# Layer-norm statistics of the first phase: per-tile aggregation replaced by whole-row Vector arithmetic over the raw moment records

A Trainium2 kernel in raw Bass, reviewed for correctness before it was run.

## The reference

~~~python
import numpy as np
import jax
import jax.numpy as jnp
def _softmax(x, axis=-1):
    return jax.nn.softmax(x, axis=axis)
def _gelu(x):
    return jax.nn.gelu(x, approximate=True)
def _silu(x):
    return jax.nn.silu(x)
def _sigmoid(x):
    return jax.nn.sigmoid(x)
def _layernorm(x, axis=-1, eps=1e-05):
    m = jnp.mean(x, axis=axis, keepdims=True)
    v = jnp.var(x, axis=axis, keepdims=True)
    return (x - m) / jnp.sqrt(v + eps)
def _scatter_add(tgt, idx, src, axis=0):
    return tgt.at[idx].add(src)
def _segment_sum(src, seg, n):
    return jax.ops.segment_sum(src, seg, n)
kernel_name = 'mk_gnn_resnorm_d2_gnn_r32_39ccb6'
def setup_inputs(seed: int=0):
    np.random.seed(seed)
    _w = jnp.asarray
    def _rec_inputs():
        import jax
        import jax.numpy as jnp
        _gk = jax.random.key(seed)
        x = -0.000202 + 1 * jax.random.normal(jax.random.fold_in(_gk, 1), (50000, 128), jnp.float32)
        src = jax.random.randint(jax.random.fold_in(_gk, 2), (25000,), 0, 50000, jnp.int32)
        dst = jnp.minimum((50000 * jax.random.uniform(jax.random.fold_in(_gk, 3), (25000,)) ** 2.0).astype(jnp.int32), 49999)
        _o = jnp.argsort(dst, stable=True)
        src = src[_o]
        dst = dst[_o]
        edge_attr_64 = -9.77346e-05 + 0.999888 * jax.random.normal(jax.random.fold_in(_gk, 11), (25000, 64), jnp.float32)
        return (x, src, dst, edge_attr_64)
    x, src, dst, edge_attr_64 = _rec_inputs()
    def _L0_gnn_setup():
        import jax, jax.numpy as jnp
        import numpy as np
        N = 50000
        NE = 25000
        D = 128
        ED = 64
        H = 8
        HD = D // H
        key = jax.random.key(seed)
        ks = jax.random.split(key, 12)
        g = lambda k, shp: jax.random.normal(k, shp, jnp.float32) * 0.05
        return {'V': jax.random.normal(ks[0], (N, D), jnp.float32), 'E': jax.random.normal(ks[1], (NE, ED), jnp.float32), 'edge_index': jax.random.randint(ks[2], (2, NE), 0, N, jnp.int32), 'Wq': g(ks[3], (D, D)), 'bq': jnp.zeros((D,), jnp.float32), 'Wk': g(ks[4], (D, D)), 'bk': jnp.zeros((D,), jnp.float32), 'Wv': g(ks[5], (D, D)), 'bv': jnp.zeros((D,), jnp.float32), 'Wb': g(ks[6], (ED, 1)), 'bb': jnp.zeros((1,), jnp.float32), 'Wo': g(ks[7], (D, D)), 'bo': jnp.zeros((D,), jnp.float32)}
    _L0_gnn_all = _L0_gnn_setup()
    _L0_gnn_in = {k: v for k, v in _L0_gnn_all.items() if k in ('Wq', 'bq', 'Wk', 'bk', 'Wv', 'bv', 'Wb', 'bb', 'Wo', 'bo')}
    del _L0_gnn_all
    def _L1_gnn_setup():
        import jax, jax.numpy as jnp
        import numpy as np
        N_NODES = 50000
        N_EDGES = 25000
        D_IN = 128
        D_OUT = 128
        ALPHA = 0.2
        key = jax.random.key(seed)
        k1, k2, k3, k4 = jax.random.split(key, 4)
        x = jax.random.normal(k1, (N_NODES, D_IN), dtype=jnp.float32)
        W = jax.random.normal(k2, (D_IN, D_OUT), dtype=jnp.float32) * (1.414 / np.sqrt(D_IN))
        a = jax.random.normal(k3, (2 * D_OUT, 1), dtype=jnp.float32) * 0.1
        edge_index = jax.random.randint(k4, (2, N_EDGES), 0, N_NODES, dtype=jnp.int64)
        return {'x': x, 'W': W, 'a': a, 'edge_index': edge_index}
    _L1_gnn_all = _L1_gnn_setup()
    _L1_gnn_in = {k: v for k, v in _L1_gnn_all.items() if k in ('W', 'a')}
    del _L1_gnn_all
    return {'x': x, 'src': src, 'dst': dst, 'edge_attr_64': edge_attr_64, 'L0_gnn_Wq': _L0_gnn_in['Wq'], 'L0_gnn_bq': _L0_gnn_in['bq'], 'L0_gnn_Wk': _L0_gnn_in['Wk'], 'L0_gnn_bk': _L0_gnn_in['bk'], 'L0_gnn_Wv': _L0_gnn_in['Wv'], 'L0_gnn_bv': _L0_gnn_in['bv'], 'L0_gnn_Wb': _L0_gnn_in['Wb'], 'L0_gnn_bb': _L0_gnn_in['bb'], 'L0_gnn_Wo': _L0_gnn_in['Wo'], 'L0_gnn_bo': _L0_gnn_in['bo'], 'L1_gnn_W': _L1_gnn_in['W'], 'L1_gnn_a': _L1_gnn_in['a']}
def reference(x, src, dst, edge_attr_64, L0_gnn_Wq, L0_gnn_bq, L0_gnn_Wk, L0_gnn_bk, L0_gnn_Wv, L0_gnn_bv, L0_gnn_Wb, L0_gnn_bb, L0_gnn_Wo, L0_gnn_bo, L1_gnn_W, L1_gnn_a):
    import jax
    import jax.numpy as jnp
    def _L0_gnn_ref(V, E, edge_index, Wq, bq, Wk, bk, Wv, bv, Wb, bb, Wo, bo):
        import jax, jax.numpy as jnp
        import numpy as np
        N = 50000
        NE = 25000
        D = 128
        ED = 64
        H = 8
        HD = D // H
        src, dest = (edge_index[0], edge_index[1])
        Q = (V[src] @ Wq + bq).reshape(-1, H, HD)
        K = (V[dest] @ Wk + bk).reshape(-1, H, HD)
        Vv = (V[dest] @ Wv + bv).reshape(-1, H, HD)
        bias = E @ Wb + bb
        scores = jnp.einsum('ehd,ehd->eh', Q, K) / np.float32(np.sqrt(HD)) + bias
        m = jax.ops.segment_max(scores, dest, num_segments=N)
        ex = jnp.exp(scores - m[dest])
        den = jax.ops.segment_sum(ex, dest, num_segments=N)
        alpha = ex / den[dest]
        Hagg = jax.ops.segment_sum(alpha[..., None] * Vv, dest, num_segments=N)
        O = Hagg.reshape(N, H * HD) @ Wo + bo
        return O
    def _L1_gnn_ref(x, W, a, edge_index):
        import jax, jax.numpy as jnp
        import numpy as np
        N_NODES = 50000
        N_EDGES = 25000
        D_IN = 128
        D_OUT = 128
        ALPHA = 0.2
        h = x @ W
        src, dst = (edge_index[0], edge_index[1])
        a1 = a[:D_OUT, 0]
        a2 = a[D_OUT:, 0]
        s1 = h @ a1
        s2 = h @ a2
        e = jax.nn.leaky_relu(s1[src] + s2[dst], negative_slope=ALPHA)
        attention = jax.nn.softmax(e)
        msgs = attention[:, None] * h[src]
        output = jax.ops.segment_sum(msgs, dst, num_segments=N_NODES)
        return output
    edge_index = jnp.stack([src, dst])
    x = _layernorm(x + _L0_gnn_ref(x, edge_attr_64, edge_index, L0_gnn_Wq, L0_gnn_bq, L0_gnn_Wk, L0_gnn_bk, L0_gnn_Wv, L0_gnn_bv, L0_gnn_Wb, L0_gnn_bb, L0_gnn_Wo, L0_gnn_bo), axis=-1)
    x = _layernorm(x + _L1_gnn_ref(x, L1_gnn_W, L1_gnn_a, edge_index), axis=-1)
    return x
_drawn_inputs = setup_inputs
def setup_inputs(seed=0):
    import zlib
    import numpy as np
    out = dict(_drawn_inputs(seed))
    spreads = {'L0_gnn_bq': (0.0, 2.0),
     'L0_gnn_bk': (0.0, 2.0),
     'L0_gnn_bv': (0.0, 0.1),
     'L0_gnn_bo': (0.0, 0.1)}
    factors = {'edge_attr_64': 200.0,
     'L0_gnn_Wq': 200.0,
     'L0_gnn_Wk': 200.0,
     'L0_gnn_Wb': 200.0,
     'L1_gnn_W': 200.0,
     'L1_gnn_a': 200.0}
    for name, (base, spread) in spreads.items():
        noise = np.random.default_rng([zlib.crc32(name.encode()), seed]).standard_normal(out[name].shape)
        drawn = base * np.exp(spread * noise) if base else spread * noise
        out[name] = jnp.asarray(drawn.astype(out[name].dtype))
    for name, factor in factors.items():
        out[name] = (out[name] * factor).astype(out[name].dtype)
    return out
~~~

## The kernel before

This version passed the check below.

Parts that the change does not touch are left out, as marked.

~~~python
import concourse.bass as bass
from concourse import mybir
from contextlib import ExitStack
def gnn_kernel(nc, x, src, dst, edge_attr, Wq, bq, Wk, bk, Wv, bv, Wb, bb, Wo, bo, W1, a1, out):
    fp32 = mybir.dt.float32
    i32 = mybir.dt.int32
    bf16 = mybir.dt.bfloat16
    ALU = mybir.AluOpType
    ACT = mybir.ActivationFunctionType
    AX = mybir.AxisListType.X
    P = 128
    N, D = x.shape
    NE = src.shape[0]
    ED = edge_attr.shape[1]
    H = 8
    HD = D // H
    G = 4
    TILES = -(-NE // (P * G)) * G
    GROUPS = TILES // G
    EP = P * TILES
    LASTROW = NE - (P - 1) * TILES
    ROWS = N // P // (GROUPS - 1)
    MAIN = P * ROWS * (GROUPS - 1)
    REST = (N - MAIN) // ROWS
    assert REST * ROWS == N - MAIN and REST <= P and 0 < LASTROW <= TILES
    GW = G * D
    BW = ROWS * D
    DH = D + 1
    EPS = 1e-5
    BIG = 1e30
    SKIP = 1e5
    SLOPE = 0.2
    LEAD = 6
    DRAIN = 7
    XS, XD, XDT, YB, NI, NX, NO, SB, XI = 4, 8, 4, 4, 3, 3, 2, 7, 4
    FIX_ROWS = 7
    EB = 7
    assert GROUPS % EB == 0
    CAPS = ((0, 16), (16, 32), (32, 46), (46, GROUPS))
    FIX = GROUPS - 4
    def late(k):
        return k % 2 == 1
    LATE = [k for k in range(GROUPS) if late(k)]
    x1_all = nc.dram_tensor("x1_all", (N + EP, D), fp32).ap()
    x1d_rows = x1_all[N:N + EP, :]
    dst_pad = nc.dram_tensor("dst_pad", (EP + 2,), i32)
    src_t = nc.dram_tensor("src_t", (TILES * P,), fp32)
    def edge_group(a, g):
        return a.rearrange("(p t) d -> p (t d)", p=P)[:, g * GW:(g + 1) * GW]
    def node_chunk(a, k):
        if k == 0:
            return a[MAIN:N, :].rearrange("(p r) d -> p (r d)", r=ROWS)
        return a[0:MAIN, :].rearrange("(p k) d -> p (k d)", p=P)[:, (k - 1) * BW:k * BW]
    def parts(k):
# ... lines 55 to 57 left out
    with ExitStack() as ctx:
        def sb(name, shape, dt=fp32):
            return ctx.enter_context(nc.sbuf_tensor(name, shape, dt))
        def sem(name):
            return ctx.enter_context(nc.semaphore(name))
        def sems(name, ring):
            return [sem(f"{name}{u}") for u in range(ring)]
        psum = ctx.enter_context(nc.psum_tensor("psum", [P, 8 * 512], fp32))
# ... lines 66 to 99 left out
        v_dst = sb("v_dst", [P, D])
        eps_cols = sb("eps_cols", [P, 2])
        sentinel = sb("sentinel", [1, 96], i32)
        src_tab, dst_tab = sb("src_tab", [P, TILES], i32), sb("dst_tab", [P, TILES], i32)
        dst_raw, prev_raw = sb("dst_raw", [P, TILES + 2], i32), sb("prev_raw", [P, TILES + 2], i32)
        dst_f, prev_f = sb("dst_f", [P, TILES + 2]), early(TILES + 2)
        same_prev, same_next = sb("same_prev", [P, TILES]), sb("same_next", [P, TILES])
        first, first_last = sb("first", [P, TILES]), sb("first_last", [P, TILES])
        scrap = early(TILES)
        last_f = early(TILES)
        at_last = sb("at_last", [P, TILES], i32)
        carry_f = sb("carry_f", [P, 8])
        carry_idx = sb("carry_idx", [P, 3], i32)
        row_base = sb("row_base", [P, 1], i32)
        pen5 = sb("pen5", [P, GROUPS, H * (G + 1)], bf16)
        pen_pad = sb("pen_pad", [P, TILES])
        whole = sb("whole", [P, H])
        whole_row = sb("whole_row", [H, P])
        src_f, src_up, src_less = (sb(n, [P, TILES]) for n in ("src_f", "src_up", "src_less"))
        src_turn = early(2, P)
        ends_f, ends_prev = early(TILES), early(TILES)
        ends_diff = sb("ends_diff", [P, TILES + 1])
        diff_high, diff_low = sb("diff_high", [P, TILES + 1], bf16), sb("diff_low", [P, TILES + 1], bf16)
        thr = sb("thr", [P, 1])
        place_i = sb("place_i", [P, TILES], i32)
        place = sb("place", [P, TILES])
        src_b = sb("src_b", [P, SB, GW])
        reach = sb("reach", [P, 2, GW], bf16)
        match = sb("match", [P, G, TILES])
        found = sb("found", [P, 2, G])
        row_of = sb("row_of", [P, 2, 3, G])
        row_tab = sb("row_tab", [P, TILES], i32)
        xs = sb("xs", [P, XS, GW])
        xsT = sb("xsT", [P, 2, GW])
        yb = sb("yb", [P, YB, GW])
        node_in = sb("node_in", [P, NI, BW])
        node_out = sb("node_out", [P, NO, BW])
        NR = G + ROWS
        nst = sb("nst", [P, NR, 6])
        nmv = sb("nmv", [P, 2, NR, 2])
        logs = sb("logs", [P, NR + ROWS])
        rstd = sb("rstd", [P, 2, NR + ROWS])
        dev = sb("dev", [P, 2, ROWS])
        shift = sb("shift", [P, 2, NR])
        ratio = sb("ratio", [P, GROUPS, ROWS])
        edge_mul = early(G * ED)
        edge_bias = sb("edge_bias", [P, 4, G])
        z5 = sb("z5", [P, 2, H * (G + 1)])
        args = sb("args", [P, 2, H, G])
        e5 = sb("e5", [P, 2, H * (G + 1)])
        inv = sb("inv", [P, H, G])
        share = sb("share", [P, G * H])
        cap_part = sb("cap_part", [P, 2, 16 * H])
        caps = sb("caps", [P, 2, H, len(CAPS)])
        cap = sb("cap", [P, 2, H])
        max_row, sum_row = sb("max_row", [H, P + 1]), sb("sum_row", [H, P + 1])
        row_args = sb("row_args", [H, 2, P])
        row_w = sb("row_w", [H, P])
        fix_m = sb("fix_m", [P, H])
        fix_args = sb("fix_args", [P, 2, H])
        fix_s = sb("fix_s", [P, 4, H])
        xf, xfT, vf, hvf, hfT = (early(D) for _ in range(5))
        yf, x1f = sb("yf", [P, D]), sb("x1f", [P, D])
        fst, fmv, flog, frs = sb("fst", [P, 6]), sb("fmv", [P, 2]), sb("flog", [P, 1]), sb("frs", [P, 2])
        xd, xdT, qT, prodT, hv, hT = (ring(n, GW) for n in (XD, XDT, 1, 2, 2, 2))
        node_x1 = ring(NX, BW)
        edge_in = ring(2, EB * G * ED)
        run_max, run_sum = (ring(GROUPS, H * (G + 1)) for _ in range(2))
        cap_mul = phase1(2 * H * 16 * G)
        s_dst = sb("s_dst", [P, TILES])
        dots = sb("dots", [P, GW])
        x1d_in = sb("x1d_in", [P, XI, GW])
        logit, logit2, att = (sb(n, [P, TILES]) for n in ("logit", "logit2", "att"))
        max_p, max_all = sb("max_p", [P, 1]), sb("max_all", [1, 1])
# ... lines 174 to 197 left out
        slot_sum, sum_done, inv_done, share_done, hv_done = (
            sem("slot_sum"), sem("sum_done"), sem("inv_done"), sem("share_done"), sem("hv_done"))
        y_done, y_stats, var_done = sem("y_done"), sem("y_stats"), sem("var_done")
        log_done, rstd_done, shift_done = sem("log_done"), sem("rstd_done"), sem("shift_done")
        y_applied, x1_applied, out_applied = sem("y_applied"), sem("x1_applied"), sem("out_applied")
# ... lines 203 to 236 left out
        STEPS = GROUPS + DRAIN
        ON_TIME = [k for k in range(GROUPS) if not late(k)]
# ... lines 239 to 560 left out
        def _(act):
# ... lines 562 to 565 left out
            def scale_rows(to, rows, n, width, scales, biases):
                for r in range(width):
                    kind = dict(func=ACT.Copy) if biases is None else dict(func=ACT.Identity, bias=biases[0:n, r:r + 1])
                    last = fn(tile(to, r), tile(rows, r), scale=scales[0:n, r:r + 1], **kind)
                return last
            logs_taken = [0]
            for s in range(STEPS):
# ... lines 573 to 578 left out
                if edge(g):
# ... lines 580 to 582 left out
                    u = (s - 1) % 2
                    scale_rows(yb[:, g % YB, :], yb[:, g % YB, :], P, G, rstd[:, u, :], shift[:, u, :])\
                        .then_inc(y_applied, 1)
                g = s - 1
                if edge(g):
                    act.wait_ge(q_mm, g + 1)
                    wait(act, prod_done, g)
                    fn(qT[:, 0, :], bank[2], ACT.Identity, bias=bcol[:, 0:1]).then_inc(q_done, 1)
                k = s - 1
                if edge(k):
                    n, u = parts(k), (s - 1) % 2
                    act.wait_ge(shift_done, s)
                    if k >= NX:
                        act.wait_ge(x1_stored[k % NX], use(k - NX, NX) * 16)
                        wait(act, out_applied, out_no(k - NX + 1))
                    scale_rows(node_x1[0:n, k % NX, :], node_in[0:n, k % NI, :], n, ROWS,
                               rstd[:, u, G:NR], shift[:, u, G:NR]).then_inc(x1_applied, 1)
                g = s - 2
                if edge(g):
                    act.wait_ge(args_done, g + 1)
                    wait(act, sum_done, g)
                    fn(e5[:, :, :].rearrange("p k (h t) -> p k h t", t=G + 1)[:, :, :, 1:G + 1], args[:, :, :, :], ACT.Exp)\
                        .then_inc(exp_w, 1)
                k = s - 1
                if edge(k) and not late(k):
                    n, o = parts(k), out_no(k)
                    act.wait_ge(x1_applied, k + 1)
                    if o >= NO:
                        act.wait_ge(out_stored[o % NO], use(o - NO, NO) * 16)
                    scale_rows(node_out[0:n, o % NO, :], node_x1[0:n, k % NX, :], n, ROWS, ratio[:, k, :], None)\
                        .then_inc(out_applied, 1)
                if edge(s):
                    act.wait_ge(xT_done, s + 1)
                    wait(act, q_mm, s - 1)
                    fn(xsT[:, s % 2, :], bank[0], ACT.Copy).then_inc(xs_turned, 1)
                    wait(act, v_mm, s - XDT + 1)
                    fn(xdT[:, s % XDT, :], bank[1], ACT.Copy).then_inc(xd_turned, 1)
                if s == 1:
                    act.wait_ge(prep_pe, 3)
                    fn(src_turn[:, 0, :], bank[6][:, 0:P], ACT.Copy)
                    fn(src_turn[0:TILES - P, 1, :], bank[6][0:TILES - P, P:2 * P], ACT.Copy).then_inc(prep_act, 1)
                    fn(whole_row[:, :], bank[6][0:H, 2 * P:3 * P], ACT.Copy).then_inc(prep_act, 1)
                if s < GROUPS + 5:
                    act.wait_ge(var_done, s + 1)
                    wait(act, shift_done, s - 1)
                    wait(act, rstd_done, s)
                    wait(act, x1_applied, min(s - 1, GROUPS))
                    wait(act, y_applied, s - 6)
                    fn(logs[:, 0:NR], nmv[:, s % 2, :, 1], ACT.Ln, bias=eps_cols[:, 0:1])
                    fn(logs[:, NR:NR + ROWS], nmv[:, s % 2, G:NR, 1], ACT.Ln, bias=eps_cols[:, 1:2], scale=1.0 + EPS)\
                        .then_inc(log_done, 1)
                    logs_taken[0] += 1
                    act.wait_ge(log_done, logs_taken[0])
                    fn(dev[:, s % 2, :], logs[:, G:NR], ACT.Exp, scale=0.5)
                    fn(rstd[:, s % 2, :], logs[:, :], ACT.Exp, scale=-0.5).then_inc(rstd_done, 1)
                if s == GROUPS:
                    act.wait_ge(fix_pe, 1)
                    fn(xfT[:, :], bank[0][:, 0:P], ACT.Copy).then_inc(fix_act, 1)
                if s == GROUPS + 1:
                    act.wait_ge(fix_pe, 2)
                    fn(vf[:, :], bank[0][:, P:2 * P], ACT.Copy).then_inc(fix_act, 1)
                if s == GROUPS + 2:
                    act.wait_ge(fix_dve, 2)
                    fn(row_args[:, :, :], row_args[:, :, :], ACT.Exp).then_inc(fix_act, 1)
                if s == GROUPS + 3:
                    act.wait_ge(fix_dve, 5)
                    fn(fix_args[:, :, :], fix_args[:, :, :], ACT.Exp).then_inc(fix_act, 1)
                if s == GROUPS + 4:
                    act.wait_ge(fix_pe, 5)
                    fn(hfT[:, :], bank[4][:, 0:P], ACT.Copy).then_inc(fix_act, 1)
                    act.wait_ge(fix_dve, 7)
                    fn(flog[:, :], fmv[:, 1:2], ACT.Ln, bias=eps_cols[:, 0:1]).then_inc(log_done, 1)
                    logs_taken[0] += 1
                    act.wait_ge(log_done, logs_taken[0])
                    fn(frs[:, 0:1], flog[:, :], ACT.Exp, scale=-0.5).then_inc(fix_act, 1)
                    act.wait_ge(fix_dve, 8)
                    fn(x1f[:, :], yf[:, :], ACT.Identity, bias=frs[:, 1:2], scale=frs[:, 0:1]).then_inc(fix_act, 1)
            ring_done(act, out_stored, len(ON_TIME), 1)
            for s in range(GROUPS + 2):
                if edge(s):
                    act.wait_ge(x1_T, s + 1)
                    wait(act, h_mm, s - 1)
                    fn(xsT[:, s % 2, :], bank[2 + s % 2], ACT.Copy).then_inc(x1_turned, 1)
                g = s - 1
# ... lines 667 to 673 left out
                if s % 2 == 0 and 0 <= j < len(LATE):
                    act.wait_ge(late_loaded[j % NI], use(j, NI) * 16)
                    if j >= NO:
                        act.wait_ge(late_stored[j % NO], use(j - NO, NO) * 16)
                    scale_rows(node_out[:, j % NO, :], node_in[:, j % NI, :], P, ROWS, ratio[:, LATE[j], :], None)\
                        .then_inc(late_applied, 1)
            act.wait_ge(neg_ready, 1)
            fn(att[:, :], logit[:, :], ACT.Exp, bias=neg_max[:, :], accum_out=exp_sum[:, :]).then_inc(exp_done, 1)
            act.wait_ge(exp_done, 1)
            for s in range(GROUPS + 3):
                if edge(s):
                    wait(act, r_chain, (s - 1) * G)
                    for t in range(G):
                        i = s * G + t
                        last = fn(tile(xa[:, s % 2, :], t), h_res[:, i * DH:i * DH + D], ACT.Copy, scale=att[:, i:i + 1])
                    last.then_inc(xa_done, 1)
                g = s - 3
                if edge(g):
                    act.wait_ge(e_var, g + 1)
                    wait(act, e_shift, g - 1)
                    wait(act, e_applied, g - 1)
                    wait(act, e_rstd, g)
                    fn(logs[:, 0:G], nmv[:, g % 2, 0:G, 1], ACT.Ln, bias=eps_cols[:, 0:1]).then_inc(e_log, 1)
                    act.wait_ge(e_log, g + 1)
                    fn(rstd[:, g % 2, 0:G], logs[:, 0:G], ACT.Exp, scale=-0.5).then_inc(e_rstd, 1)
                    act.wait_ge(e_shift, g + 1)
                    if g >= YB:
                        act.wait_ge(e_scat[g % YB], use(g - YB, YB) * 16 * G)
                    scale_rows(yb[:, g % YB, :], bank[g % 4], P, G, rstd[:, g % 2, :], shift[:, g % 2, :])\
                        .then_inc(e_applied, 1)
            act.wait_ge(f_dve, 3)
            fn(flog[:, :], fmv[:, 1:2], ACT.Ln, bias=eps_cols[:, 0:1]).then_inc(f_act, 1)
            act.wait_ge(f_act, 1)
            fn(frs[:, 0:1], flog[:, :], ACT.Exp, scale=-0.5).then_inc(f_act, 1)
            act.wait_ge(f_dve, 4)
            fn(total[:, :], yf[:, :], ACT.Identity, bias=frs[:, 1:2], scale=frs[:, 0:1]).then_inc(f_act, 1)
        @block.vector
        def _(dve):
            v = nc.vector
            c = Chain(dve, chain)
            v.memset(ones[:, :], 1.0)
            v.memset(ones_bf[:, :], 1.0)
            v.memset(eps_cols[:, 0:1], EPS)
            v.memset(eps_cols[:, 1:2], EPS * EPS)
            v.memset(bias_parts[:, :, :], 0.0)
            v.memset(nmv[:, :, :, :], 1.0)
            v.memset(pen5[:, :, :], -BIG)
            v.memset(slot(z5[:, 1, :], 0), -BIG)
            v.memset(e5[:, :, :], 0.0)
            v.memset(max_row[:, 0:1], -BIG)
            v.memset(sum_row[:, 0:1], 0.0)
            v.memset(part[:, :], 0.0)
            v.memset(carryT[:, 0:1], 0.0)
            v.memset(ends_diff[:, TILES:TILES + 1], float(TILES))
            dve.wait_ge(consts_in, 16 * 13)
            v.tensor_copy(a_wide[:, :], a_col[:, 1:2].to_broadcast([P, P])).then_inc(prep_dve, 1)
            c.link(v.tensor_copy(bias_high[:, :, :], bias_rows[:, :, :]))
            v.tensor_copy(bias_parts[0:1, :, :], bias_high[0:1, :, :])
            c.link(v.tensor_tensor(bias_rest[:, :, :], bias_rows[:, :, :], bias_high[:, :, :], ALU.subtract))
            c.link(v.tensor_copy(bias_mid[:, :, :], bias_rest[:, :, :]))
            v.tensor_copy(bias_parts[32:33, :, :], bias_mid[32:33, :, :])
            v.tensor_tensor(bias_parts[64:65, :, :], bias_rest[64:65, :, :], bias_mid[64:65, :, :], ALU.subtract)
            dve.wait_ge(prep_pe, 2)
            v.tensor_copy(v_dst[:, :], bank[1][:, 0:D])
            v.tensor_copy(w1[:, D:DH], bank[1][:, D:DH]).then_inc(prep_dve, 1)
            dve.wait_ge(edges_in, 32)
            dve.wait_ge(lists_in, 96)
            dve.wait_ge(built, 4)
            c.link(v.tensor_copy(dst_f[:, :], dst_raw[:, :]))
            cur, prv, nxt = dst_f[:, 1:TILES + 1], dst_f[:, 0:TILES], dst_f[:, 2:TILES + 2]
            v.tensor_copy(src_f[:, :], src_tab[:, :])
            v.tensor_tensor(same_prev[:, :], cur, prv, ALU.is_equal)
            c.link(v.tensor_scalar(first[:, :], cur, dst_f[:, 0:1], None, ALU.is_equal))
            v.tensor_scalar(whole[:, :], first[:, TILES - 1:TILES].to_broadcast([P, H]), 1.0, BIG,
                            ALU.subtract, ALU.mult).then_inc(prep_dve, 1)
            c.link(v.memset(same_prev[:, 0:1], 0.0))
            pens = pen5[:, :, :].rearrange("p g (h t) -> p g h t", t=G + 1)
            for h in range(H):
                v.tensor_scalar(pens[:, :, h, 1:G + 1], same_prev[:, :].rearrange("p (g t) -> p g t", t=G), 1.0, BIG,
                                ALU.subtract, ALU.mult)
            def tables():
                v.tensor_copy(prev_f[:, :], prev_raw[:, :])
# ... lines 756 to 767 left out
                v.tensor_copy(carry_idx[:, 0:1], carry_f[:, 3:4])
                v.tensor_tensor(carry_f[:, 4:5], carry_f[:, 2:3], first[:, 0:1], ALU.subtract)
                v.tensor_tensor(scrap[:, :], prev_f[:, 1:TILES + 1], prev_f[:, 2:TILES + 2], ALU.not_equal)
                v.tensor_tensor(first_last[:, :], first[:, :], same_next[:, :], ALU.mult)
                v.scalar_tensor_tensor(last_f[:, :], same_next[:, :], SKIP, cur, ALU.mult, ALU.add)
                c.link(v.tensor_tensor(ends_f[:, :], cur, nxt, ALU.not_equal))
                v.tensor_scalar(carry_f[:, 5:6], carry_f[:, 4:5], 1.0, SKIP, ALU.add, ALU.mult)
                v.tensor_tensor(first_last[:, :], first[:, :], first_last[:, :], ALU.subtract)
                v.scalar_tensor_tensor(ends_prev[:, :], prev_f[:, 1:TILES + 1], 1.0, scrap[:, :], ALU.add, ALU.mult)
                v.scalar_tensor_tensor(ends_f[:, :], cur, 1.0, ends_f[:, :], ALU.add, ALU.mult)
# ... lines 778 to 780 left out
                v.tensor_tensor(carry_f[:, 7:8], carry_f[:, 0:1], carry_f[:, 1:2], ALU.add)
                c.link(v.tensor_tensor(ends_diff[:, 0:TILES], ends_f[:, :], ends_prev[:, :], ALU.subtract))
                v.memset(ends_diff[0:1, TILES:TILES + 1], 0.0)
                v.tensor_copy(carry_idx[:, 1:2], carry_f[:, 6:7])
                c.link(v.tensor_tensor(carry_f[:, 4:5], carry_f[:, 7:8], carry_f[:, 5:6], ALU.add))
                c.link(v.tensor_copy(diff_high[:, :], ends_diff[:, :]))
                v.tensor_tensor(diff_low[:, :], ends_diff[:, :], diff_high[:, :], ALU.subtract)
                c.link(v.tensor_copy(carry_idx[:, 2:3], carry_f[:, 4:5]))
            def attr_count(b):
                return sum(16 * (2 + (j * EB * G < LASTROW)) for j in range(b % 2, b + 1, 2))
            def per_head(a):
                return a.rearrange("p (t h) -> p h t", t=G)
            def reach_of(r):
                dve.wait_ge(src_in[r % SB], use(r, SB) * 16)
                wait(dve, rows_mm, r - 1)
                v.tensor_scalar(reach[:, r % 2, :], src_b[:, r % SB, :], thr[:, :], None, ALU.is_ge)\
                    .then_inc(reach_done, 1)
            def rows_at(r):
                u, cols = r % 2, slice(r * G, (r + 1) * G)
                dve.wait_ge(rows_mm, r + 1)
                wait(dve, found_done, r)
                pair = psum[:, 0:1024].rearrange("p (t w) -> p t w", t=G)
                v.tensor_tensor(row_of[:, u, 0, :], pair[:, :, TILES], src_less[:, cols], ALU.add)
                for t in range(G):
                    last = v.scalar_tensor_tensor(out=match[:, t, :], in0=pair[:, t, 0:TILES],
                                                  scalar=src_up[:, r * G + t:r * G + t + 1], op0=ALU.is_equal,
                                                  in1=place[:, :], op1=ALU.mult, accum_out=found[:, u, t:t + 1])
                last.then_inc(found_done, 1)
                dve.wait_ge(found_done, r + 1)
                c.link(v.tensor_tensor(row_of[:, u, 1, :], row_of[:, u, 0, :], found[:, u, :], ALU.add))
                c.link(v.scalar_tensor_tensor(row_of[:, u, 2, :], found[:, u, :], 0.0, row_of[:, u, 1, :],
                                              ALU.is_gt, ALU.mult))
                v.tensor_tensor(row_tab[:, cols], row_of[:, u, 2, :], src_f[:, cols], ALU.add).then_inc(row_done, 1)
            for s in range(STEPS):
                if 1 <= s <= GROUPS + 5:
                    k, u = s - 1, (s - 1) % 2
                    dve.wait_ge(rstd_done, s)
                    wait(dve, x1_applied, min(s - 2, GROUPS))
                    wait(dve, y_applied, s - 7)
                    if edge(k):
                        v.tensor_tensor(ratio[:, k, :], rstd[:, u, NR:NR + ROWS], dev[:, u, :], ALU.mult)
                    v.scalar_tensor_tensor(shift[:, u, :], nmv[:, u, :, 0], -1.0, rstd[:, u, 0:NR], ALU.mult, ALU.mult)\
                        .then_inc(shift_done, 1)
                g = s - 3
                if edge(g):
                    dve.wait_ge(exp_w, g + 1)
                    wait(dve, slot_sum, g)
                    v.tensor_tensor_scan(run_sum[:, g, :], e5[:, 0, :], e5[:, 1, :], 0.0, ALU.mult, ALU.add)\
                        .then_inc(sum_done, 1)
                g = s - 5
                if edge(g):
                    dve.wait_ge(o_mm, g + 1)
                    if g >= YB:
                        dve.wait_ge(x1d_stored[g % YB], use(g - YB, YB) * 16)
                    v.tensor_tensor(yb[:, g % YB, :], xd[:, g % XD, :], bank[6], ALU.add).then_inc(y_done, 1)
                g = s - 3
                if edge(g):
                    dve.wait_ge(sum_done, g + 1)
                    wait(dve, share_done, g)
                    v.reciprocal(inv[:, :, :], five(run_sum[:, g, :])[:, :, 1:G + 1]).then_inc(inv_done, 1)
                g = s - 2
                if edge(g):
                    dve.wait_ge(s_mm, g + 1)
                    dve.wait_ge(attr_sum, g + 1)
                    wait(dve, args_done, g)
                    v.scalar_tensor_tensor(five(z5[:, 1, :])[:, :, 1:G + 1], per_head(bank[4][:, 0:G * H]), bb_col[:, :],
                                           edge_bias[:, g % 4, :].unsqueeze(1).to_broadcast([P, H, G]),
                                           ALU.add, ALU.add).then_inc(score_done, 1)
                    wait(dve, max_done, g)
                    if g:
                        v.tensor_copy(slot(z5[:, 1, :], 0), slot(run_max[:, g - 1, :], G)).then_inc(slot_max, 1)
                g = s - 1
                if edge(g):
                    b = g // EB
                    if g % EB == 0:
                        dve.wait_ge(attr_in[b % 2], attr_count(b))
# ... lines 857 to 874 left out
                if edge(g):
                    dve.wait_ge(y_done, g + 1)
                    wait(dve, var_done, s)
                    for t in range(G):
                        last = v.bn_stats(nst[:, t, :], tile(yb[:, g % YB, :], t))
                    last.then_inc(y_stats, 1)
                g = s - 2
# ... lines 882 to 886 left out
                if edge(k):
                    n = parts(k)
                    rows = node_in[0:n, k % NI, :].rearrange("p (r d) -> p r d", r=ROWS)
                    dve.wait_ge(node_loaded[k % NI], use(k, NI) * 16)
                    v.tensor_tensor(rows, rows, bo_row[0:n, :].unsqueeze(1).to_broadcast([n, ROWS, D]), ALU.add)\
                        .then_inc(node_biased, 1)
                g = s - 2
                if edge(g):
                    dve.wait_ge(fall_done, g + 1)
                    wait(dve, exp_w, g)
                    v.tensor_tensor(args[:, :, :, :],
                                    z5[:, :, :].rearrange("p k (h t) -> p k h t", t=G + 1)[:, :, :, 1:G + 1],
                                    five(run_max[:, g, :])[:, :, 1:G + 1].unsqueeze(1).to_broadcast([P, 2, H, G]),
                                    ALU.subtract).then_inc(args_done, 1)
                g = s - 1
                if edge(g):
                    dve.wait_ge(q_done, g + 1)
                    dve.wait_ge(k_mm, g + 1)
                    wait(dve, s_mm, g - 1)
                    v.scalar_tensor_tensor(prodT[:, g % 2, :], bank[3], bcol[:, 1:2], qT[:, 0, :], ALU.add, ALU.mult)\
                        .then_inc(prod_done, 1)
                    dve.wait_ge(attr_mul, g + 1)
                    wait(dve, score_done, g - 3)
                    v.tensor_reduce(edge_bias[:, g % 4, :], edge_mul[:, :].rearrange("p (t e) -> p t e", t=G), AX,
                                    ALU.add).then_inc(attr_sum, 1)
                g = s - 3
                if edge(g):
                    dve.wait_ge(v_mm, g + 1)
                    dve.wait_ge(share_done, g + 1)
                    wait(dve, hv_T, g - 1)
                    v.tensor_tensor(hv[:, g % 2, :].rearrange("p (q c) -> p q c", c=HD),
                                    bank[5].rearrange("p (q c) -> p q c", c=HD),
                                    share[:, :].unsqueeze(2).to_broadcast([P, G * H, HD]), ALU.mult).then_inc(hv_done, 1)
                g = s - 2
                if edge(g):
                    wait(dve, sum_done, g)
                    if g:
                        v.tensor_copy(slot(e5[:, 1, :], 0), slot(run_sum[:, g - 1, :], G)).then_inc(slot_sum, 1)
                k = s
                if edge(k):
                    n = parts(k)
                    dve.wait_ge(node_biased, k + 1)
                    wait(dve, var_done, s)
                    for r in range(ROWS):
                        last = v.bn_stats(nst[0:n, G + r, :], tile(node_in[0:n, k % NI, :], r))
                    last.then_inc(node_stats, 1)
                if s < GROUPS + 5:
                    wait(dve, rstd_done, s - 1)
                    wait(dve, shift_done, s - 1)
                    if edge(s - 5):
                        dve.wait_ge(y_stats, s - 4)
                        for t in range(G):
                            last = v.bn_aggr(nmv[:, s % 2, t, :], nst[:, t, :])
                    if edge(k):
                        dve.wait_ge(node_stats, k + 1)
                        for r in range(ROWS):
                            last = v.bn_aggr(nmv[0:n, s % 2, G + r, :], nst[0:n, G + r, :])
                    last.then_inc(var_done, 1)
                for b, (lo, hi) in enumerate(CAPS):
                    if s - 3 == hi - 1:
                        n = hi - lo
                        wait(dve, cap_done, b)
                        for i, run in enumerate((run_max, run_sum)):
                            mul = cap_mul[:, i * H * n * G:(i + 1) * H * n * G]
                            last = v.tensor_tensor(mul.rearrange("p (g h t) -> p g h t", h=H, t=G),
                                                   run[:, lo:hi, :].rearrange("p g (h t) -> p g h t", h=H)[:, :, :, 1:G + 1],
                                                   first_last[:, lo * G:hi * G].rearrange("p (g t) -> p g t", t=G)
                                                   .unsqueeze(2).to_broadcast([P, n, H, G]), ALU.mult)
                        last.then_inc(cap_mult, 1)
                        dve.wait_ge(cap_mult, b + 1)
                        for i in range(2):
                            mul = cap_mul[:, i * H * n * G:(i + 1) * H * n * G]
                            last = v.tensor_reduce(cap_part[:, i, 0:n * H], mul.rearrange("p (q t) -> p q t", t=G), AX,
                                                   ALU.add)
                        last.then_inc(cap_part_done, 1)
                        dve.wait_ge(cap_part_done, b + 1)
                        for i in range(2):
                            last = v.tensor_reduce(caps[:, i, :, b], cap_part[:, i, 0:n * H]
                                                   .rearrange("p (g h) -> p h g", h=H), AX, ALU.add)
                        last.then_inc(cap_done, 1)
                if s == 1:
                    tables()
                    c.link(v.memset(scrap[:, 0:1], 0.0))
                    v.tensor_copy(scrap[:, 0:1], thr[:, :]).then_inc(prep_dve, 1)
                if s == GROUPS + 2:
                    dve.wait_ge(fix_pe, 3)
                    dve.wait_ge(cap_done, len(CAPS))
                    v.tensor_tensor_scan(max_row[:, 1:P + 1], whole_row[:, :], bank[2][0:H, 0:P], -BIG,
                                         ALU.add, ALU.max).then_inc(fix_dve, 1)
                    v.tensor_reduce(cap[:, :, :].rearrange("p i h -> p (i h)"),
                                    caps[:, :, :, :].rearrange("p i h b -> p (i h) b"), AX, ALU.add)
                    dve.wait_ge(fix_dve, 1)
                    v.tensor_tensor(row_args[:, 1, :], bank[2][0:H, 0:P], max_row[:, 1:P + 1], ALU.subtract)
                    c.link(v.tensor_tensor(row_args[:, 0, :], max_row[:, 0:P], max_row[:, 1:P + 1], ALU.subtract))
                    v.tensor_tensor(row_args[:, 0, :], row_args[:, 0, :], whole_row[:, :], ALU.add).then_inc(fix_dve, 1)
                if s == GROUPS + 3:
# ... lines 983 to 988 left out
                    dve.wait_ge(fix_dve, 4)
                    v.tensor_tensor(fix_args[:, 0, :], bank[3][:, 0:H], fix_m[:, :], ALU.subtract)
                    v.tensor_tensor(fix_args[:, 1, :], cap[:, 0, :], fix_m[:, :], ALU.subtract).then_inc(fix_dve, 1)
                if s == GROUPS + 4:
                    dve.wait_ge(fix_act, 4)
# ... lines 994 to 1004 left out
                    c.link(v.bn_stats(fst[:, :], yf[:, :]))
                    v.bn_aggr(fmv[:, :], fst[:, :]).then_inc(fix_dve, 1)
                    dve.wait_ge(fix_act, 6)
                    v.scalar_tensor_tensor(frs[:, 1:2], fmv[:, 0:1], -1.0, frs[:, 0:1], ALU.mult, ALU.mult)\
# ... lines 1009 to 1015 left out
            def dots_of(g):
                dve.wait_ge(x1d_got[g % XI], use(g, XI) * 16)
                wait(dve, dots_done, g)
                for t in range(G):
                    last = v.tensor_tensor_reduce(out=dots[:, t * D:(t + 1) * D], in0=tile(x1d_in[:, g % XI, :], t),
                                                  in1=v_dst[:, :], scale=1.0, scalar=0.0, op0=ALU.mult, op1=ALU.add,
                                                  accum_out=s_dst[:, g * G + t:g * G + t + 1])
                last.then_inc(dots_done, 1)
# ... lines 1024 to 1047 left out
            for s in range(GROUPS + 3):
# ... lines 1049 to 1068 left out
                def moments(tiles):
                    for t in tiles:
                        last = v.bn_stats(nst[:, t, :], tile(bank[b % 4], t))
                    return last
                def combine(tiles):
                    for t in tiles:
                        last = v.bn_aggr(nmv[:, b % 2, t, :], nst[:, t, :])
                    return last
                running(0)
# ... lines 1078 to 1082 left out
                if edge(i):
                    dve.wait_ge(e_rstd, i + 1)
                    wait(dve, e_applied, i - 1)
                    v.scalar_tensor_tensor(shift[:, i % 2, 0:G], nmv[:, i % 2, 0:G, 0], -1.0, rstd[:, i % 2, 0:G],
                                           ALU.mult, ALU.mult).then_inc(e_shift, 1)
                if edge(b):
# ... lines 1089 to 1109 left out
            c.link(v.bn_stats(fst[:, :], yf[:, :]))
            v.bn_aggr(fmv[:, :], fst[:, :]).then_inc(f_dve, 1)
            dve.wait_ge(f_act, 2)
            v.scalar_tensor_tensor(frs[:, 1:2], fmv[:, 0:1], -1.0, frs[:, 0:1], ALU.mult, ALU.mult).then_inc(f_dve, 1)
_INS = ["x", "src", "dst", "edge_attr_64", "L0_gnn_Wq", "L0_gnn_bq", "L0_gnn_Wk", "L0_gnn_bk", "L0_gnn_Wv",
        "L0_gnn_bv", "L0_gnn_Wb", "L0_gnn_bb", "L0_gnn_Wo", "L0_gnn_bo", "L1_gnn_W", "L1_gnn_a"]
def kernel(**inputs):
# ... lines 1117 to 1122 left out
    for name in _INS:
        a = np.ascontiguousarray(inputs[name])
        arrays[f"in_{name}"] = a
        args.append(nc.dram_tensor(f"in_{name}", a.shape, mb.dt.from_np(a.dtype), kind="ExternalInput").ap())
    args.append(nc.dram_tensor("out_dram", inputs["x"].shape, mb.dt.float32, kind="ExternalOutput").ap())
# ... lines 1128 to 1130 left out
~~~

## The change

In the software-pipelined first phase, each step normalises four edge tiles and eight node rows. Until now each of these needed its own `bn_aggr` to turn its six-number record into a mean and a variance. The change combines all twelve records at once with five short Vector instructions: add the two half means, add the two half sums of squares, and add a quarter of the squared mean difference. The results go into a double-buffered `spread` tile that feeds the logarithms on the Scalar engine and the `shift` computation, which saves Vector instructions per step. `nmv` shrinks to the four slots that the last phase still uses.

~~~diff
--- before.py
+++ after.py
@@ -135,9 +135,10 @@
         node_in = sb("node_in", [P, NI, BW])
         node_out = sb("node_out", [P, NO, BW])
         NR = G + ROWS
         nst = sb("nst", [P, NR, 6])
-        nmv = sb("nmv", [P, 2, NR, 2])
+        spread = sb("spread", [P, 2, 5, NR])
+        nmv = sb("nmv", [P, 2, G, 2])
         logs = sb("logs", [P, NR + ROWS])
         rstd = sb("rstd", [P, 2, NR + ROWS])
         dev = sb("dev", [P, 2, ROWS])
         shift = sb("shift", [P, 2, NR])
@@ -627,10 +628,10 @@
                     wait(act, shift_done, s - 1)
                     wait(act, rstd_done, s)
                     wait(act, x1_applied, min(s - 1, GROUPS))
                     wait(act, y_applied, s - 6)
-                    fn(logs[:, 0:NR], nmv[:, s % 2, :, 1], ACT.Ln, bias=eps_cols[:, 0:1])
-                    fn(logs[:, NR:NR + ROWS], nmv[:, s % 2, G:NR, 1], ACT.Ln, bias=eps_cols[:, 1:2], scale=1.0 + EPS)\
+                    fn(logs[:, 0:NR], spread[:, s % 2, 4, :], ACT.Ln, bias=eps_cols[:, 0:1])
+                    fn(logs[:, NR:NR + ROWS], spread[:, s % 2, 4, G:NR], ACT.Ln, bias=eps_cols[:, 1:2], scale=1.0 + EPS)\
                         .then_inc(log_done, 1)
                     logs_taken[0] += 1
                     act.wait_ge(log_done, logs_taken[0])
                     fn(dev[:, s % 2, :], logs[:, G:NR], ACT.Exp, scale=0.5)
@@ -715,9 +716,9 @@
             v.memset(ones_bf[:, :], 1.0)
             v.memset(eps_cols[:, 0:1], EPS)
             v.memset(eps_cols[:, 1:2], EPS * EPS)
             v.memset(bias_parts[:, :, :], 0.0)
-            v.memset(nmv[:, :, :, :], 1.0)
+            v.memset(nst[:, :, :], 1.0)
             v.memset(pen5[:, :, :], -BIG)
             v.memset(slot(z5[:, 1, :], 0), -BIG)
             v.memset(e5[:, :, :], 0.0)
             v.memset(max_row[:, 0:1], -BIG)
@@ -818,9 +819,9 @@
                     wait(dve, x1_applied, min(s - 2, GROUPS))
                     wait(dve, y_applied, s - 7)
                     if edge(k):
                         v.tensor_tensor(ratio[:, k, :], rstd[:, u, NR:NR + ROWS], dev[:, u, :], ALU.mult)
-                    v.scalar_tensor_tensor(shift[:, u, :], nmv[:, u, :, 0], -1.0, rstd[:, u, 0:NR], ALU.mult, ALU.mult)\
+                    v.scalar_tensor_tensor(shift[:, u, :], spread[:, u, 0, :], -0.5, rstd[:, u, 0:NR], ALU.mult, ALU.mult)\
                         .then_inc(shift_done, 1)
                 g = s - 3
                 if edge(g):
                     dve.wait_ge(exp_w, g + 1)
@@ -934,15 +935,17 @@
                     wait(dve, rstd_done, s - 1)
                     wait(dve, shift_done, s - 1)
                     if edge(s - 5):
                         dve.wait_ge(y_stats, s - 4)
-                        for t in range(G):
-                            last = v.bn_aggr(nmv[:, s % 2, t, :], nst[:, t, :])
                     if edge(k):
                         dve.wait_ge(node_stats, k + 1)
-                        for r in range(ROWS):
-                            last = v.bn_aggr(nmv[0:n, s % 2, G + r, :], nst[0:n, G + r, :])
-                    last.then_inc(var_done, 1)
+                    m = spread[:, s % 2, :, :]
+                    v.tensor_tensor(m[:, 0, :], nst[:, :, 1], nst[:, :, 4], ALU.add)
+                    v.tensor_tensor(m[:, 2, :], nst[:, :, 2], nst[:, :, 5], ALU.add)
+                    c.link(v.tensor_tensor(m[:, 1, :], nst[:, :, 1], nst[:, :, 4], ALU.subtract))
+                    c.link(v.scalar_tensor_tensor(m[:, 3, :], m[:, 1, :], 0.25, m[:, 1, :], ALU.mult, ALU.mult))
+                    v.scalar_tensor_tensor(m[:, 4, :], m[:, 2, :], 1.0 / D, m[:, 3, :], ALU.mult, ALU.add)\
+                        .then_inc(var_done, 1)
                 for b, (lo, hi) in enumerate(CAPS):
                     if s - 3 == hi - 1:
                         n = hi - lo
                         wait(dve, cap_done, b)
~~~

## The check

The check is the build for the chip, then a run in the instruction-level simulator with its race detector on. The run must end, and the outputs must be finite and agree with the reference within bounds. The ways it can end:

A. it passes
B. a data race: two accesses to the same memory (SBUF, PSUM or DRAM) that nothing orders, a PSUM bank conflict among them
C. a semaphore race: a wait that different increments can meet, or an increment or clear that is not ordered with a wait and can change what the wait sees
D. deadlock or hang: instructions wait on each other for ever, whether the build finds the cycle, the simulator stops, or the run times out
E. NaN or inf turns up in an output or on the way
F. wrong values: finite, but they differ from the reference by more than the check allows
G. a read of memory that was never written or still holds another tile's data, or an access out of bounds
H. the build refuses the kernel: no space, an operand or instruction that the hardware rules do not allow, or a check of the builder such as low-precision accumulation
I. the chip stops the program with an error

## The review, before the run

**Sizes.** NE = 25000 gives TILES = 196 and GROUPS = 49. ROWS = 390 // 48 = 8, so NR = 12, and REST = 106.

**Arithmetic.** The code takes a record as (count, mean, sum of squared deviations), twice, with 64 elements in each half.
- The mean is (a + b)/2. Row 0 holds a + b and `shift` multiplies it by -0.5, which is right.
- The variance is (M2a + M2b)/128 + (a − b)²/4. Row 3 is `m1 * 0.25 * m1` and row 4 is `m2 * (1.0 / D) + m3`, which is right.
- If fields 2 and 5 held a plain variance, the result would be wrong. Nothing shown here states the layout, but the `1.0 / D` factor fits a sum of squares.
- Both terms are non-negative, so `Ln` with EPS stays finite.

**Read-after-write on the Vector engine.** Rows 0 and 2 are issued before the linked row 1. Row 3 is linked before row 4. Provided `link` increments and waits, as its other uses imply, row 4 sees rows 2 and 3. Its `var_done` follows every earlier write in program order, as the old `last.then_inc` did.

**Reuse of `spread[:, s % 2]`.**
- Scalar read row 4 at step s−2, before `rstd_done` reached s−1. `wait(dve, rstd_done, s - 1)` covers that read.
- `shift` read row 0 of the same half during step s−1, when it made increment s−1. `wait(dve, shift_done, s - 1)` covers it.
- Rows 1 to 3 were last read at step s−2, before var_done = s−1. `rstd_done` ≥ s−1 implies this, including in the steps past GROUPS where the node block's own wait is skipped.
- The `shift` read follows `dve.wait_ge(rstd_done, s)`, which implies var_done ≥ s.

**`nst`.** The combination now reads all 12 records on all 128 partitions at every step.
- At steps 0 to 4 the edge slots hold the new `memset(nst, 1.0)`, giving variance 2/128.
- At step 0 partitions 106 to 127 of the node slots also hold the memset value.
- After step 48 the node slots hold the last chunk.
- No read is of unwritten bytes. Many linked instructions order the memset before the first use.
- Fresh records are covered by `y_stats` and `node_stats`. Overwrites in the next step are covered by `wait(dve, var_done, s)` in front of both `bn_stats` groups.

**Counts.** `var_done` still rises once for each s < GROUPS + 5, and the Scalar engine's `var_done` wait is unchanged. `chain` gains 108 increments, each waited for by its own engine at once. There is no new cross-engine wait, so no new cycle.

**`nmv` at four slots.** The last-phase lines shown index `0:G` or `t` from the tile lists. `combine` writes it there before `e_var` lets Scalar read it, so losing its memset is harmless. The last first-phase read of `nst` precedes a linked `bn_stats(fst)`, so the later overwrites are ordered.

**Operands.** All APs of the five new instructions are [128, 12] fp32 in SBUF starting at partition 0. The step of six elements is an ordinary free step. The two-input operations therefore start in the same quadrant.

**Space.** `spread` adds 480 bytes per partition and `nmv` gives back 128, a net +352. The visible tensors outside the reused region come to about 103 KB. If `h_res` is TILES × 129 fp32, it adds 101,136 bytes. That is about 204 KB before the unseen weights, against roughly 212,992 bytes usable (the Trainium skill, "SBUF — State Buffer"). The margin cannot be computed from what is shown.

**Least trust:** the SBUF margin for `spread`, then the record layout of `bn_stats`. The ordering closes everywhere it was traced.

A 81%, B 3%, C 1%, D 1%, E 1%, F 5%, G 1%, H 6%, I 1%.

Forecast: A

## The result

The version passed the check. It also gave the right result on a Trainium2 chip.

## An earlier try

An earlier version of this change read memory that it had not written, or went out of bounds:

~~~text
RuntimeError: Attempt to read data for sbuf tensor nst (id: 60) accessed memory that's partially uninitialized
~~~

From that version to this one:

~~~diff
--- before.py
+++ after.py
@@ -131,19 +131,19 @@
         row_tab = sb("row_tab", [P, TILES], i32)
         xs = sb("xs", [P, XS, GW])
         xsT = sb("xsT", [P, 2, GW])
         yb = sb("yb", [P, YB, GW])
         node_in = sb("node_in", [P, NI, BW])
         node_out = sb("node_out", [P, NO, BW])
         NR = G + ROWS
         nst = sb("nst", [P, NR, 6])
         spread = sb("spread", [P, 2, 5, NR])
-        nmv = sb("nmv", [P, 2, NR, 2])
+        nmv = sb("nmv", [P, 2, G, 2])
         logs = sb("logs", [P, NR + ROWS])
         rstd = sb("rstd", [P, 2, NR + ROWS])
         dev = sb("dev", [P, 2, ROWS])
         shift = sb("shift", [P, 2, NR])
         ratio = sb("ratio", [P, GROUPS, ROWS])
         edge_mul = early(G * ED)
         edge_bias = sb("edge_bias", [P, 4, G])
         z5 = sb("z5", [P, 2, H * (G + 1)])
         args = sb("args", [P, 2, H, G])
@@ -711,19 +711,19 @@
         @block.vector
         def _(dve):
             v = nc.vector
             c = Chain(dve, chain)
             v.memset(ones[:, :], 1.0)
             v.memset(ones_bf[:, :], 1.0)
             v.memset(eps_cols[:, 0:1], EPS)
             v.memset(eps_cols[:, 1:2], EPS * EPS)
             v.memset(bias_parts[:, :, :], 0.0)
-            v.memset(nmv[:, :, :, :], 1.0)
+            v.memset(nst[:, :, :], 1.0)
             v.memset(pen5[:, :, :], -BIG)
             v.memset(slot(z5[:, 1, :], 0), -BIG)
             v.memset(e5[:, :, :], 0.0)
             v.memset(max_row[:, 0:1], -BIG)
             v.memset(sum_row[:, 0:1], 0.0)
             v.memset(part[:, :], 0.0)
             v.memset(carryT[:, 0:1], 0.0)
             v.memset(ends_diff[:, TILES:TILES + 1], float(TILES))
             dve.wait_ge(consts_in, 16 * 13)
~~~

## Which parts matter

Each of these was run through the same check:

- the change without its part at lines 719 to 719 (from `v.memset(nmv[:, :, :, :], 1.0)`) of the kernel before: read memory that it had not written, or went out of bounds ("RuntimeError: Attempt to read data for sbuf tensor nst (id: 60) accessed memory that's partially uninitialized")
- the change without its part at lines 938 to 944 (from `for t in range(G):`) of the kernel before: was refused by the build ("IndexError: index 4 for dimension 2 is out of range [0, 4) for [128, 2, 4, 2]. Note bass does not support negative indexing. /   line 1129, in kernel: gnn_kernel(nc, *args) /   line 711, in gnn_kernel: @block.vector")

## Why

The new block reads fields 1, 2, 4 and 5 of all twelve `nst` records, on all 128 partitions, at every step with s < GROUPS + 5. The old block aggregated only the records that were fresh, under `edge(s - 5)` and `edge(k)`, and only on `0:n` partitions for the node rows. The full-width readers were then `Ln` and the `shift` instruction on `nmv`, which is why `nmv` carried the memset.

The change moves the first full-width read one tensor upstream. The initial value has to move with it, and `v.memset(nst[:, :, :], 1.0)` does so.

At step 0 no edge tile has statistics yet, since the combine takes them first at s = 5. Node chunk 0 has REST = 106 partitions (848 // 8). Without the memset, the first `tensor_tensor` over `nst[:, :, 1]` and `nst[:, :, 4]` meets unwritten bytes in both places.

Two runs decide this point. The earlier try memset `nmv` and stopped with `nst` "partially uninitialized". The present version with only the memset part left out stopped with the same message.

The run that kept the old `bn_aggr` loops was refused with "index 4 for dimension 2". It shows that shrinking `nmv` to G slots and replacing the loops belong together. It says nothing about ordering or arithmetic.

**Chain inside the block.** Row 3 reads row 1, and row 4 reads rows 2 and 3. The Trainium skill ("VectorE: DVE Perf Modes") states that Vector program order alone does not make a read after a write safe. Both dependent steps sit behind `c.link(...)`, and row 2 is issued before the linked row 1. Dropping either link would leave an unordered read (not run).

**Reuse of a `spread` half.** Step s rewrites the half of step s−2. `wait(dve, rstd_done, s - 1)` follows Scalar's two `Ln` reads of row 4. `wait(dve, shift_done, s - 1)` follows the Vector read of row 0. Both waits stood there for `nmv` and fit the new tensor unchanged. They are not the only cover: `dve.wait_ge(rstd_done, s)` near the head of the step already comes after those `Ln` reads.

**Producer to readers.** `var_done` now sits on the last of the five instructions and still rises once per step for s < GROUPS + 5, which is 54 times. Scalar's `act.wait_ge(var_done, s + 1)` keeps its meaning. Row 0, read for `shift`, is covered through `rstd_done`, which comes after `var_done`.

**Overwriting `nst`.** Both `bn_stats` groups that write `nst` in the first phase stand behind `wait(dve, var_done, s)`, so the previous combine has finished reading.

**Unused slots.** Memset records give a variance of 2/128, so the logarithm is finite. In the steps after the last node chunk, the node slots hold that chunk's old records. Their results go nowhere, because `ratio` and the node scaling are guarded by `edge(k)`.

**Numbers.** The sum of half means with -0.5, the `0.25` on the squared difference and the `1.0 / D` on the sum form the exact combination for two 64-element halves. A factor of -1.0 left in `shift` would double the subtracted mean (not run). The pass, and the right result on the chip, support this reading of the record.

The evidence does not settle whether each wait is needed, whether another memset value would do, or how near the SBUF limit the kernel stands. It shows that the 352 extra bytes per partition fit.

## On a chip

This version gave the right result on a Trainium2 chip, so for the run made nothing is left open. The refusal of unwritten `nst` bytes is the simulator's rule; what the chip would do with them in slots whose results are discarded was not run, and nothing shown settles it.

## The review in hindsight

The forecast was right. The deciding step was under `nst`: "The combination now reads all 12 records on all 128 partitions at every step", followed by the two gaps, edge slots at steps 0 to 4 and partitions 106 to 127 at step 0, each closed by the new memset. That is the fault of the earlier try and of the run without the memset part, and the review found it by counting trips and partitions.

The ordering part also held: each half of `spread` was matched to the wait that frees it. The SBUF margin, named as the place of least trust, was left as not computable from what is shown, and the build accepted it. The record layout was inferred from the `1.0 / D` factor, and the results bear the inference out.

## What to carry to other kernels

When guarded per-tile instructions are replaced by one instruction over a whole tensor, list which slots and partitions the guards used to skip, and check that each is written before the first trip. When a wide read moves to another tensor, check whether that tensor needs an initial memset of its own, and check the reads that remain on the old tensor before its memset is dropped. When a tensor is shrunk in the same change, check every remaining index into it.
